# A change to a kernel

A Trainium2 kernel in Tile for eight cores. Each change is traced through the code before it is run; then its result is given, and at the end why.

## The inputs

From the reference program:

~~~python
kernel_name = 'mk_decoder_postln_d1_seqx_r4_3c8a14'
~~~

The reference program's inputs, by name, type and shape, before any split over the cores:

~~~text
x: bfloat16 [16, 128, 256]
ctx_1024: bfloat16 [16, 128, 256]
L0_attn_wq: bfloat16 [16, 256, 16]
L0_attn_bq: bfloat16 [16, 1, 16]
L0_attn_wk: bfloat16 [16, 256, 16]
L0_attn_bk: bfloat16 [16, 1, 16]
L0_attn_wv: bfloat16 [16, 256, 16]
L0_attn_bv: bfloat16 [16, 1, 16]
L0_attn_wo: bfloat16 [256, 256]
L0_attn_bo: bfloat16 [256]
L0_xattn_w: bfloat16 [256]
L0_xattn_u: bfloat16 [256]
L0_ffn_Wg: bfloat16 [8, 256]
L0_ffn_W1: bfloat16 [8, 256, 1024]
L0_ffn_b1: bfloat16 [8, 1024]
L0_ffn_W2: bfloat16 [8, 1024, 256]
L0_ffn_b2: bfloat16 [8, 256]
~~~

## The kernel

This version passes the check below.

~~~python
import math
import concourse.bass as bass
import concourse.tile as tile
from concourse import mybir
F32 = mybir.dt.float32
BF = mybir.dt.bfloat16
ALU = mybir.AluOpType
ACT = mybir.ActivationFunctionType
AX = mybir.AxisListType
P = 128
NB = 2
NE = 8
SPLIT = 3
EPS = 1e-5
def input_shard_spec():
    allc = ("core_a", "core_b", "hbm")
    return {"x": (allc, None, None), "ctx_1024": (allc, None, None)}
def kernel(tc, ins, outs):
    nc = tc.nc
    out = outs[0]
    x, ctx = ins["x"], ins["ctx_1024"]
    wq, wk, wv = ins["L0_attn_wq"], ins["L0_attn_wk"], ins["L0_attn_wv"]
    bq, bk, bv = ins["L0_attn_bq"], ins["L0_attn_bk"], ins["L0_attn_bv"]
    wo, bo = ins["L0_attn_wo"], ins["L0_attn_bo"]
    xw, xu = ins["L0_xattn_w"], ins["L0_xattn_u"]
    Wg, W1, b1, W2, b2 = (ins["L0_ffn_" + k] for k in ("Wg", "W1", "b1", "W2", "b2"))
    with (
        tc.sbuf_pool(name="const", bufs=1) as cp,
        tc.sbuf_pool(name="wts", bufs=1) as wp,
        tc.sbuf_pool(name="work", bufs=1) as sp,
        tc.sbuf_pool(name="gel", bufs=3) as gp,
        tc.psum_pool(name="ps", bufs=1) as pp,
    ):
        def psum(k, shape, dt=F32):
            return pp.tile(shape, dt, name=f"bank{k}", tag=f"bank{k}")
        def sb(shape, dt, name):
            return sp.tile(shape, dt, name=name)
        bqk_row = cp.tile([P, 2, 256], BF, name="bqk_row")
        bvo_row = cp.tile([P, 2, 256], BF, name="bvo_row")
        jt = cp.tile([P, 256], BF, name="jt")
        nhalf = cp.tile([P, 1], F32, name="nhalf")
        e0 = cp.tile([P, P], BF, name="e0")
        ident = cp.tile([P, P], BF, name="ident")
        nident = cp.tile([P, P], BF, name="nident")
        identf = cp.tile([P, P], F32, name="identf")
        for t_, v in ((ident, 1.0), (nident, -1.0), (identf, 1.0)):
            nc.gpsimd.memset(t_[:], 0.0)
            nc.gpsimd.affine_select(out=t_[:], in_=t_[:], compare_op=ALU.not_equal, fill=v,
                                    base=0, pattern=[[-1, P]], channel_multiplier=1)
        x_sb = [sb([P, 256], BF, f"x_sb{b}") for b in range(NB)]
        wq_sb, wk_sb, wv_sb = (sb([P, 16, 2, 16], BF, n) for n in ("wq_sb", "wk_sb", "wv_sb"))
        svB = sb([4, P], BF, "svB")
        ctx_sb = sb([P, NB, 256], BF, "ctx_sb")
        wo_sb = sb([P, 2, 256], BF, "wo_sb")
        w1_sb = [wp.tile([P, 2, 1024], BF, name=f"w1_{e}") for e in range(NE)]
        w2_sb = [wp.tile([P, 8, 256], BF, name=f"w2_{e}") for e in range(NE)]
        wg_sb = sb([NE, 256], BF, "wg_sb")
        b1_sb = sb([64, P], BF, "b1_sb")
        b2_sb = sb([NE, 256], BF, "b2_sb")
        def load_qkv(eng, dst, src):
            eng.dma_start(out=dst[:].rearrange("p h j e -> p h (j e)"), in_=src.rearrange("h (p j) e -> p h (j e)", j=2))
        def setup():
            nc.vector.memset(nhalf[:], -0.5)
            nc.vector.memset(bqk_row[:], 0.0)
            nc.vector.memset(jt[:], 0.0)
            nc.vector.memset(bvo_row[:], 0.0)
            nc.vector.memset(e0[:], 0.0)
            nc.vector.memset(e0[0:1, :], 1.0)
        def loads():
            nc.sync.dma_start(out=x_sb[0][:], in_=x[0])
            load_qkv(nc.scalar, wq_sb, wq)
            nc.sync.dma_start(out=bqk_row[0:1, 0, :], in_=bq.rearrange("h o e -> o (h e)"))
            load_qkv(nc.scalar, wk_sb, wk)
            nc.sync.dma_start(out=bqk_row[0:1, 1, :], in_=bk.rearrange("h o e -> o (h e)"))
            nc.sync.dma_start(out=x_sb[1][:], in_=x[1])
            load_qkv(nc.sync, wv_sb, wv)
            nc.sync.dma_start(out=bvo_row[0:1, 0, :], in_=bv.rearrange("h o e -> o (h e)"))
            nc.sync.dma_start(out=wo_sb[:], in_=wo.rearrange("(c p) i -> p c i", p=P))
            nc.sync.dma_start(out=bvo_row[0:1, 1, :], in_=bo.rearrange("(o d) -> o d", o=1))
            nc.sync.dma_start(out=ctx_sb[:], in_=ctx.rearrange("b t d -> t b d"))
            for e in range(NE):
                nc.sync.dma_start(out=w1_sb[e][:], in_=W1[e].rearrange("(k p) f -> p k f", p=P))
                if e == 0:
                    nc.sync.dma_start(out=b1_sb[:], in_=b1.rearrange("e (f p) -> (e f) p", p=P))
                    nc.sync.dma_start(out=wg_sb[:], in_=Wg[:, :])
                    nc.sync.dma_start(out=b2_sb[:], in_=b2[:, :])
                nc.sync.dma_start(out=w2_sb[e][:], in_=W2[e].rearrange("(f p) d -> p f d", p=P))
        nc.gpsimd.dma_start(out=svB[0:2, :], in_=xw.rearrange("(c p) -> c p", c=2))
        nc.gpsimd.dma_start(out=svB[2:4, :], in_=xu.rearrange("(c p) -> c p", c=2))
        mask = cp.tile([P, 2], F32, name="mask")
        warm = cp.tile([P, 1], F32, name="warm")
        ebase = cp.tile([P, NE], F32, name="ebase")
        nc.gpsimd.memset(ebase[:], math.e)
        v1 = [sb([P, 16, 17], BF, f"v1_{b}") for b in range(NB)]
        for b in range(NB):
            nc.gpsimd.memset(v1[b][:, :, 16:17], 1.0)
        tm1 = cp.tile([P, P], F32, name="tm1")
        nc.gpsimd.iota(tm1[:, 1:P], pattern=[[1, P - 1]], base=0, channel_multiplier=0,
                       allow_small_or_imprecise_dtypes=True)
        nc.gpsimd.memset(tm1[:, 0:1], 0.0)
        As = [sb([P, 2, P], BF, f"As{b}") for b in range(NB)]
        Bs = [sb([P, 2, P], BF, f"Bs{b}") for b in range(NB)]
        st = [sb([P, 9], F32, f"st{i}") for i in range(6)]
        for t_ in As + Bs:
            nc.gpsimd.memset(t_[:, :, 0:2], 0.0)
        for t_ in st:
            nc.gpsimd.memset(t_[:, 6:8], 0.0)
            nc.gpsimd.memset(t_[:, 8:9], 256 * EPS)
        def ln_stats(i, src):
            nc.vector.bn_stats(st[i][:, 0:6], src)
            mv = sb([P, 2], F32, f"mv{i}")
            nc.vector.bn_aggr(mv[:], st[i][:])
            rstd = sb([P, 1], F32, f"rstd{i}")
            nc.gpsimd.tensor_tensor(out=rstd[:], in0=mv[:, 1:2], in1=nhalf[:], op=ALU.pow)
            return mv, rstd
        def ln_apply(ms, src, dst):
            nc.vector.tensor_scalar(out=dst, in0=src, scalar1=ms[0][:, 0:1], scalar2=ms[1][:], op0=ALU.subtract, op1=ALU.mult)
        xT = [sb([P, 2, P], BF, f"xT{b}") for b in range(NB)]
        qT = [sb([P, 2, P], BF, f"qT{b}") for b in range(NB)]
        km = [sb([P, 2, 2, P], BF, f"km{b}") for b in range(NB)]
        m = [sb([P, 16], BF, f"m{b}") for b in range(NB)]
        PT = [sb([P, 4, 4, P], BF, f"PT{b}") for b in range(NB)]
        ps_s, ps_t, ps_o, ps_y, ps_x1, ps_y2, ps_x2 = {}, {}, {}, {}, {}, {}, {}
        x1, x2, lnv = {}, {}, {}
        wq_c = sb([P, 2, 256], BF, "wq_c")
        wk_c = sb([P, 2, 256], BF, "wk_c")
        def junk(n, k, w=256):
            ps = psum(k, [P, 256])
            for _ in range(n):
                nc.tensor.matmul(ps[:, 0:w], lhsT=jt[:, 0:P], rhs=jt[:, 0:w], start=True, stop=True)
        def masks():
            for par in range(2):
                nc.vector.reduce_sum(mask[:, par:par + 1], ident[:].rearrange("p (a b e) -> p b a e", b=2, e=16)[:, par], axis=AX.XY)
        def xpose(b, k):
            ps = psum(k, [P, 2, P], BF)
            for j in range(2):
                nc.tensor.transpose(ps[:, j], x_sb[b][:].rearrange("p (d j) -> p j d", j=2)[:, j], ident[:])
            (nc.scalar.copy if b else nc.vector.tensor_copy)(xT[b][:], ps[:])
        def wcopy(dst, src):
            nc.vector.tensor_copy(dst[:].rearrange("p j (h e) -> p j h e", e=16), src[:].rearrange("p h j e -> p j h e"))
        def proj(b, w_c, i, k):
            ps = psum(k, [P, 2, P])
            for g in range(2):
                gs = slice(g * P, (g + 1) * P)
                for j in range(2):
                    nc.tensor.matmul(ps[:, g], lhsT=w_c[:, j, gs], rhs=xT[b][:, j], start=(j == 0), stop=False)
                nc.tensor.matmul(ps[:, g], lhsT=bqk_row[:, i, gs], rhs=e0[:], start=False, stop=True)
            return ps
        def proj_q(b, k):
            nc.scalar.copy(qT[b][:], proj(b, wq_c, 0, k)[:])
        ps_k = {}
        def proj_k(b, k):
            ps_k[b] = proj(b, wk_c, 1, k)
        def kmask(b, par, act):
            if act:
                nc.scalar.activation(km[b][:, par], ps_k[b][:], ACT.Copy, scale=mask[:, par:par + 1])
            else:
                nc.vector.tensor_scalar(out=km[b][:, par], in0=ps_k[b][:], scalar1=mask[:, par:par + 1], scalar2=None, op0=ALU.mult)
        ps_v = {}
        def proj_v(b, k):
            ps_v[b] = psum(k, [P, 16, 16])
            for j in range(2):
                nc.tensor.matmul(ps_v[b][:], lhsT=xT[b][:, j], rhs=wv_sb[:, :, j, :], start=(j == 0), stop=False)
            nc.tensor.matmul(ps_v[b][:], lhsT=e0[:], rhs=bvo_row[:, 0].rearrange("p (h e) -> p h e", e=16), start=False, stop=True)
        def v_copy(b):
            nc.scalar.copy(v1[b][:, :, 0:16], ps_v[b][:])
        woT = sb([P, 2, 256], BF, "woT")
        ctxT = sb([P, 2, NB, P], BF, "ctxT")
        ed = sb([P, 2, 2], F32, "ed")
        eu = sb([P, 2], F32, "eu")
        tme = sb([P, 2, P], F32, "tme")
        svT = sb([P, 4], F32, "svT")
        ps_wo = {}
        def out_weights(k):
            ps_wo[0] = psum(k, [P, 2, 256], BF)
            for c in range(2):
                for i in range(2):
                    nc.tensor.transpose(ps_wo[0][:, i, c * P:(c + 1) * P], wo_sb[:, c, i * P:(i + 1) * P], ident[:])
        def wo_copy():
            nc.vector.tensor_copy(woT[:], ps_wo[0][:])
        def scan_weights(k):
            ps_sv = psum(k, [P, 4], BF)
            nc.tensor.transpose(ps_sv[:], svB[:], ident[:4, :4])
            nc.vector.tensor_copy(svT[:], ps_sv[:])
        def scan_exps():
            nc.scalar.activation(eu[:], svT[:, 2:4], ACT.Exp)
            nc.scalar.activation(ed[:, 0], svT[:, 0:2], ACT.Exp, scale=-1.0)
            nc.scalar.activation(ed[:, 1], svT[:, 0:2], ACT.Exp)
            for c in range(2):
                nc.gpsimd.tensor_scalar(out=tme[:, c], in0=tm1[:], scalar1=eu[:, c:c + 1], scalar2=None, op0=ALU.mult)
        def ctx_xpose(b, k):
            ps_ct = psum(k, [P, 2, P], BF)
            for c in range(2):
                nc.tensor.transpose(ps_ct[:, c], ctx_sb[:, b, c * P:(c + 1) * P], ident[:])
            nc.scalar.copy(ctxT[:, :, b], ps_ct[:])
        def score(b, r, k):
            rows = slice(32 * r, 32 * r + 32)
            ps_s[b, r] = psum(k, [P, 2, 2, P])
            for g in range(2):
                nc.tensor.matmul(ps_s[b, r][:, g], lhsT=qT[b][rows, g], rhs=km[b][rows, :, g], start=True, stop=True)
        def rowmax(b, r):
            nc.vector.reduce_max(m[b][:, 4 * r:4 * r + 4].rearrange("p (g h) -> p g h", g=2), ps_s[b, r][:], axis=AX.X)
        def score_t(b, r, k):
            rows = slice(32 * r, 32 * r + 32)
            ps_t[b, r] = psum(k, [P, 4, P])
            for i in range(4):
                nc.tensor.matmul(ps_t[b, r][:, i], lhsT=km[b][rows, i % 2, i // 2], rhs=qT[b][rows, i // 2],
                                 start=(i == 0), stop=False, skip_group_check=True)
        def submax(b, r):
            for i in range(4):
                nc.tensor.matmul(ps_t[b, r][:, i], lhsT=m[b][:, 4 * r + i:4 * r + i + 1].to_broadcast([P, P]), rhs=nident[:],
                                 start=False, stop=(i == 3), skip_group_check=True)
            nc.scalar.activation(PT[b][:, r], ps_t[b, r][:], ACT.Exp, scale=0.25)
        def pv(b, r, k):
            if r == 0:
                ps_o[b] = psum(k, [P, 16, 17])
            for i in range(4):
                h = 8 * (i // 2) + 2 * r + i % 2
                nc.tensor.matmul(ps_o[b][:, h], lhsT=PT[b][:, r, i], rhs=v1[b][:, h], start=True, stop=True)
        att, attT = {}, {}
        def normalize(b):
            rs = sb([P, 16, 1], F32, f"rs{b}")
            nc.vector.reciprocal(rs[:], ps_o[b][:, :, 16:17])
            att[b] = sb([P, 16, 16], BF, f"att{b}")
            nc.vector.tensor_tensor(out=att[b][:], in0=ps_o[b][:, :, 0:16], in1=rs[:].to_broadcast([P, 16, 16]), op=ALU.mult)
        def y_init(b, k):
            ps_y[b] = psum(k, [P, 256])
            nc.tensor.matmul(ps_y[b][:], lhsT=ident[:], rhs=x_sb[b][:], start=True, stop=False)
            nc.tensor.matmul(ps_y[b][:], lhsT=e0[:], rhs=bvo_row[:, 1], start=False, stop=False)
        def att_xpose(b, k):
            ps_at = psum(k, [P, 2, P], BF)
            for c in range(2):
                nc.tensor.transpose(ps_at[:, c], att[b][:].rearrange("p h e -> p (h e)")[:, c * P:(c + 1) * P], ident[:])
            attT[b] = sb([P, 2, P], BF, f"attT{b}")
            nc.scalar.copy(attT[b][:], ps_at[:])
        def y_proj(b):
            for c in range(2):
                nc.tensor.matmul(ps_y[b][:], lhsT=attT[b][:, c], rhs=woT[:, c], start=False, stop=(c == 1))
        def ln1_stats(b):
            lnv[b] = ln_stats(b, ps_y[b][:])
        def ln1(b):
            x1[b] = sb([P, 256], F32, f"x1_{b}")
            ln_apply(lnv[b], ps_y[b][:], x1[b][:])
        def x1_xpose(b, k):
            ps_x1[b] = psum(k, [P, 2, P])
            for c in range(2):
                nc.tensor.transpose(ps_x1[b][:, c], x1[b][:, c * P:(c + 1) * P], identf[:])
        EK, ENK, x1T, KV, T1, Y = ([sb([P, 2, P], BF, f"{n}{b}") for b in range(NB)] for n in ("EK", "ENK", "x1T", "KV", "T1_", "Y"))
        def exps(b):
            for c in range(2):
                nc.scalar.activation(ENK[b][:, c], ps_x1[b][:, c], ACT.Exp, scale=-1.0, bias=svT[:, 2 + c:3 + c])
            nc.scalar.activation(EK[b][:], ps_x1[b][:], ACT.Exp)
            nc.gpsimd.tensor_tensor(out=T1[b][:], in0=EK[b][:], in1=tme[:], op=ALU.mult)
        def x1_copy(b):
            nc.scalar.copy(x1T[b][:], ps_x1[b][:])
        def scan(b, dst, i, src, c):
            nc.vector.tensor_tensor_scan(out=dst[b][:, c, 2:P], data0=ed[:, i, c:c + 1].to_broadcast([P, P - 2]),
                                         data1=src[b][:, c, 1:P - 1], initial=0.0, op0=ALU.mult, op1=ALU.add)
        def scan_b(b):
            for c in range(2):
                scan(b, Bs, 1, ENK, c)
        def kv(b):
            nc.vector.tensor_tensor(out=KV[b][:], in0=EK[b][:], in1=ctxT[:, :, b], op=ALU.mult)
            nc.vector.tensor_tensor(out=Y[b][:], in0=KV[b][:], in1=Bs[b][:], op=ALU.mult)
        def scan_a(b):
            for c in range(2):
                scan(b, As, 0, KV, c)
        def y2_part(b, t_, k=None, last=False):
            if k is not None:
                ps_y2[b] = psum(k, [P, 2, P])
            for c in range(2):
                nc.tensor.matmul(ps_y2[b][:, c], lhsT=t_[b][:, c], rhs=ident[:], start=(k is not None and c == 0),
                                 stop=(last and c == 1), skip_group_check=True)
        def ln2_stats(b):
            lnv[b] = ln_stats(2 + b, ps_y2[b][:].rearrange("p c d -> p (c d)"))
        def ln2(b):
            x2[b] = sb([P, 256], BF, f"x2_{b}")
            ln_apply(lnv[b], ps_y2[b][:].rearrange("p c d -> p (c d)"), x2[b][:])
        x2T = [sb([P, 2, P], BF, f"x2T{b}") for b in range(NB)]
        x2TT = sb([P, 2, NB, P], BF, "x2TT")
        def x2_xpose(b, k):
            ps = psum(k, [P, 2, P], BF)
            for c in range(2):
                nc.tensor.transpose(ps[:, c], x2[b][:, c * P:(c + 1) * P], ident[:])
            nc.vector.tensor_copy(x2TT[:, :, b], ps[:])
        wgT = sb([P, 2, NE], BF, "wgT")
        b1T = sb([P, 64], F32, "b1T")
        def ffn_weights(k1, k2):
            ps_wg = psum(k1, [P, 2, NE], BF)
            for c in range(2):
                nc.tensor.transpose(ps_wg[:, c], wg_sb[:, c * P:(c + 1) * P], ident[:NE, :NE])
            nc.vector.tensor_copy(wgT[:], ps_wg[:])
            ps_b1 = psum(k2, [P, 64], BF)
            nc.tensor.transpose(ps_b1[:], b1_sb[:], ident[:64, :64])
            nc.vector.tensor_copy(b1T[:], ps_b1[:])
        G, acc, ge, GT = {}, {}, {}, {}
        def gate1(b, k):
            ps_lg = psum(k, [P, NE])
            for c in range(2):
                nc.tensor.matmul(ps_lg[:], lhsT=x2TT[:, c, b], rhs=wgT[:, c], start=(c == 0), stop=(c == 1))
            mx = sb([P, 1], F32, f"mx{b}")
            nc.vector.reduce_max(mx[:], ps_lg[:], axis=AX.X)
            lg = sb([P, NE], F32, f"lg{b}")
            nc.vector.tensor_scalar(out=lg[:], in0=ps_lg[:], scalar1=mx[:], scalar2=None, op0=ALU.subtract)
            ge[b] = sb([P, NE], F32, f"ge{b}")
            nc.gpsimd.tensor_tensor(out=ge[b][:], in0=ebase[:], in1=lg[:], op=ALU.pow)
        def gate2(b):
            gs = sb([P, 1], F32, f"gs{b}")
            nc.vector.reduce_sum(gs[:], ge[b][:], axis=AX.X)
            nc.vector.reciprocal(gs[:], gs[:])
            G[b] = sb([P, NE], F32, f"G{b}")
            nc.vector.tensor_scalar(out=G[b][:], in0=ge[b][:], scalar1=gs[:], scalar2=None, op0=ALU.mult)
        def gate3(b, k):
            ps_gt = psum(k, [NE, P])
            nc.tensor.transpose(ps_gt[:], G[b][:], identf[:])
            GT[b] = sb([NE, P], BF, f"GT{b}")
            nc.vector.tensor_copy(GT[b][:], ps_gt[:])
        def gate4(b, k):
            ps_b = psum(k, [P, 256])
            nc.tensor.matmul(ps_b[:], lhsT=GT[b][:], rhs=b2_sb[:], start=True, stop=True)
            acc[b] = sb([P, 256], F32, f"acc{b}")
            nc.vector.tensor_tensor(out=acc[b][:], in0=ps_b[:], in1=x2[b][:], op=ALU.add)
        gel, ps_e = {}, {}
        segs = [(e, (0,)) for e in range(SPLIT)] + [(e, (0, 1)) for e in range(SPLIT, NE)] + [(e, (1,)) for e in range(SPLIT)]
        units = [(s, u) for s in range(len(segs)) for u in range(2 * len(segs[s][1]))]
        def fts(s):
            return 4 // len(segs[s][1])
        def up(i):
            s, u = units[i]
            e, bs = segs[s]
            n, w = len(bs), fts(s)
            if u == 0:
                gel[s] = gp.tile([P, 8, n, P], BF, name="gel", tag="gel")
            ps_h = psum(i % 3, [P, w, n, P])
            rhs = x2TT[:] if n == 2 else x2TT[:, :, bs[0]:bs[0] + 1]
            for f in range(w):
                ft = w * u + f
                for k in range(2):
                    nc.tensor.matmul(ps_h[:, f], lhsT=w1_sb[e][:, k, ft * P:(ft + 1) * P], rhs=rhs[:, k], start=(k == 0), stop=(k == 1))
            for f in range(w):
                ft = w * u + f
                nc.scalar.activation(gel[s][:, ft], ps_h[:, f], ACT.Gelu_apprx_tanh, bias=b1T[:, e * 8 + ft:e * 8 + ft + 1])
        def down(i):
            s, u = units[i]
            e, bs = segs[s]
            w = fts(s)
            for j, b in enumerate(bs):
                if u == 0:
                    ps_e[b] = psum(3 + 2 * b + s % 2, [P, 256])
                for ft in range(w * u, w * u + w):
                    nc.tensor.matmul(ps_e[b][:], lhsT=gel[s][:, ft, j], rhs=w2_sb[e][:, ft], start=(ft == 0), stop=(ft == 7))
            if w * u + w == 8:
                for b in bs:
                    nc.vector.scalar_tensor_tensor(out=acc[b][:], in0=ps_e[b][:], scalar=G[b][:, e:e + 1], in1=acc[b][:], op0=ALU.mult, op1=ALU.add)
        def finish(b):
            mine = sb([P, 256], BF, f"mine{b}")
            ln_apply(ln_stats(4 + b, acc[b][:]), acc[b][:], mine[:])
            every = sb([P, 8, 256], BF, f"every{b}")
            with tc.collective(replica_groups=[list(range(8))], shared_outs=[every[:]], sems=1, stream=b) as cc:
                (recv,) = cc.sems
                cc.remote_dma_broadcast_einops(every[:], mine[:], remote_sem=recv, repeat="R p f -> S p R f")
                cc.wait_inc(recv, 16, acquire=[every[:]])
            nc.sync.dma_start(out=out.rearrange("(r b) t d -> b t r d", b=NB)[b], in_=every[:])
        ET = mybir.EngineType
        with tc.manual_schedule(engines={ET.PE, ET.Activation, ET.DVE, ET.SP}):
            setup()
            loads()
            nc.scalar.activation(warm[:], nhalf[:], ACT.Exp)
            junk(8, 3)
            masks()
            xpose(0, 2)
            junk(6, 3)
            wcopy(wq_c, wq_sb)
            proj_q(0, 0)
            wcopy(wk_c, wk_sb)
            proj_k(0, 1)
            kmask(0, 0, False)
            kmask(0, 1, True)
            xpose(1, 2)
            proj_v(0, 7)
            v_copy(0)
            for r in range(4):
                score(0, r, r)
            for r in range(4):
                score_t(0, r, 4 + r)
            rowmax(0, 0)
            submax(0, 0)
            proj_q(1, 0)
            rowmax(0, 1)
            submax(0, 1)
            proj_k(1, 1)
            rowmax(0, 2)
            submax(0, 2)
            out_weights(2)
            rowmax(0, 3)
            submax(0, 3)
            proj_v(1, 3)
            kmask(1, 0, False)
            kmask(1, 1, False)
            wo_copy()
            pv(0, 0, 4)
            pv(0, 1, 4)
            scan_weights(5)
            v_copy(1)
            pv(0, 2, 4)
            for r in range(4):
                score(1, r, r)
            pv(0, 3, 4)
            for r in range(3):
                score_t(1, r, 5 + r)
            rowmax(1, 0)
            submax(1, 0)
            normalize(0)
            att_xpose(0, 0)
            y_init(0, 4)
            rowmax(1, 1)
            y_proj(0)
            submax(1, 1)
            ln1_stats(0)
            score_t(1, 3, 1)
            rowmax(1, 2)
            submax(1, 2)
            scan_exps()
            ctx_xpose(0, 0)
            pv(1, 0, 5)
            pv(1, 1, 5)
            ln1(0)
            x1_xpose(0, 2)
            exps(0)
            rowmax(1, 3)
            submax(1, 3)
            scan_b(0)
            x1_copy(0)
            pv(1, 2, 5)
            kv(0)
            pv(1, 3, 5)
            y_init(1, 3)
            scan_a(0)
            y2_part(0, x1T, 0)
            normalize(1)
            att_xpose(1, 7)
            y2_part(0, T1)
            y2_part(0, Y)
            y2_part(0, As, last=True)
            ln2_stats(0)
            y_proj(1)
            ffn_weights(5, 6)
            ln1_stats(1)
            ctx_xpose(1, 7)
            ln2(0)
            x2_xpose(0, 7)
            ln1(1)
            x1_xpose(1, 1)
            exps(1)
            x1_copy(1)
            extra = {
                0: [lambda: gate1(0, 7), lambda: scan_b(1)],
                1: [lambda: kv(1), lambda: scan_a(1), lambda: gate2(0), lambda: y2_part(1, x1T, 6)],
                2: [lambda: gate3(0, 7), lambda: y2_part(1, T1), lambda: y2_part(1, Y), lambda: y2_part(1, As, last=True),
                    lambda: ln2_stats(1), lambda: gate4(0, 5)],
                3: [lambda: ln2(1)],
                4: [lambda: x2_xpose(1, 7)],
                5: [lambda: gate1(1, 7)],
                9: [lambda: gate2(1)],
                10: [lambda: gate3(1, 7)],
                11: [lambda: gate4(1, 7)],
            }
            n = len(units)
            lag = 2
            done0 = 2 * SPLIT + 4 * (NE - SPLIT)
            for i in range(n + lag):
                if i < n:
                    up(i)
                for f in extra.get(i, []):
                    f()
                if i >= lag:
                    down(i - lag)
                    if i - lag == done0 - 1:
                        finish(0)
            finish(1)
~~~

## The check

Each version is built for the chip and then run in the instruction-level simulator with its race detector on. The run must end, and the outputs must be finite and agree with the reference within bounds. A version can fail by a data race, a semaphore race, a deadlock, NaN or inf, wrong values, a read of memory that it has not written, or a refusal by the build. The simulator fills memory that was never written with NaN and refuses most reads of bytes that still belong to an earlier tile. Tile gives a tile its slot at its first write; tiles of one tag take their slots in the order in which the code first writes them, while other ready work may be reordered; a deadlock over slots is found when the kernel is built.

## Change 1, to the kernel above

~~~diff
--- before.py
+++ after.py
@@ -138,24 +138,27 @@
             (nc.scalar.copy if b else nc.vector.tensor_copy)(xT[b][:], ps[:])
         def wcopy(dst, src):
             nc.vector.tensor_copy(dst[:].rearrange("p j (h e) -> p j h e", e=16), src[:].rearrange("p h j e -> p j h e"))
-        def proj(b, w_c, i, k):
+        def proj(b, w_c, i, g, dst):
+            gs = slice(g * P, (g + 1) * P)
+            for j in range(2):
+                nc.tensor.matmul(dst, lhsT=w_c[:, j, gs], rhs=xT[b][:, j], start=(j == 0), stop=False)
+            nc.tensor.matmul(dst, lhsT=bqk_row[:, i, gs], rhs=e0[:], start=False, stop=True)
+        def proj_q(b, k):
             ps = psum(k, [P, 2, P])
             for g in range(2):
-                gs = slice(g * P, (g + 1) * P)
-                for j in range(2):
-                    nc.tensor.matmul(ps[:, g], lhsT=w_c[:, j, gs], rhs=xT[b][:, j], start=(j == 0), stop=False)
-                nc.tensor.matmul(ps[:, g], lhsT=bqk_row[:, i, gs], rhs=e0[:], start=False, stop=True)
-            return ps
-        def proj_q(b, k):
-            nc.scalar.copy(qT[b][:], proj(b, wq_c, 0, k)[:])
+                proj(b, wq_c, 0, g, ps[:, g])
+            nc.scalar.copy(qT[b][:], ps[:])
         ps_k = {}
-        def proj_k(b, k):
-            ps_k[b] = proj(b, wk_c, 1, k)
-        def kmask(b, par, act):
+        def proj_k(b, g, k):
+            ps_k[b, g] = psum(k, [P, P])
+            proj(b, wk_c, 1, g, ps_k[b, g][:])
+        def kmask(b, g, act):
             if act:
-                nc.scalar.activation(km[b][:, par], ps_k[b][:], ACT.Copy, scale=mask[:, par:par + 1])
+                for par in range(2):
+                    nc.scalar.activation(km[b][:, par, g], ps_k[b, g][:], ACT.Copy, scale=mask[:, par:par + 1])
             else:
-                nc.vector.tensor_scalar(out=km[b][:, par], in0=ps_k[b][:], scalar1=mask[:, par:par + 1], scalar2=None, op0=ALU.mult)
+                nc.vector.tensor_tensor(out=km[b][:, :, g], in0=ps_k[b, g][:].unsqueeze(1).to_broadcast([P, 2, P]),
+                                        in1=mask[:].unsqueeze(2).to_broadcast([P, 2, P]), op=ALU.mult)
         ps_v = {}
         def proj_v(b, k):
             ps_v[b] = psum(k, [P, 16, 16])
@@ -219,10 +222,8 @@
                 nc.tensor.matmul(ps_o[b][:, h], lhsT=PT[b][:, r, i], rhs=v1[b][:, h], start=True, stop=True)
         att, attT = {}, {}
         def normalize(b):
-            rs = sb([P, 16, 1], F32, f"rs{b}")
-            nc.vector.reciprocal(rs[:], ps_o[b][:, :, 16:17])
             att[b] = sb([P, 16, 16], BF, f"att{b}")
-            nc.vector.tensor_tensor(out=att[b][:], in0=ps_o[b][:, :, 0:16], in1=rs[:].to_broadcast([P, 16, 16]), op=ALU.mult)
+            nc.vector.tensor_tensor(out=att[b][:], in0=ps_o[b][:, :, 0:16], in1=ps_o[b][:, :, 16:17].to_broadcast([P, 16, 16]), op=ALU.divide)
         def y_init(b, k):
             ps_y[b] = psum(k, [P, 256])
             nc.tensor.matmul(ps_y[b][:], lhsT=ident[:], rhs=x_sb[b][:], start=True, stop=False)
@@ -252,7 +253,7 @@
             nc.scalar.activation(EK[b][:], ps_x1[b][:], ACT.Exp)
             nc.gpsimd.tensor_tensor(out=T1[b][:], in0=EK[b][:], in1=tme[:], op=ALU.mult)
         def x1_copy(b):
-            nc.scalar.copy(x1T[b][:], ps_x1[b][:])
+            (nc.vector.tensor_copy if b else nc.scalar.copy)(x1T[b][:], ps_x1[b][:])
         def scan(b, dst, i, src, c):
             nc.vector.tensor_tensor_scan(out=dst[b][:, c, 2:P], data0=ed[:, i, c:c + 1].to_broadcast([P, P - 2]),
                                          data1=src[b][:, c, 1:P - 1], initial=0.0, op0=ALU.mult, op1=ALU.add)
@@ -318,8 +319,7 @@
         def gate4(b, k):
             ps_b = psum(k, [P, 256])
             nc.tensor.matmul(ps_b[:], lhsT=GT[b][:], rhs=b2_sb[:], start=True, stop=True)
-            acc[b] = sb([P, 256], F32, f"acc{b}")
-            nc.vector.tensor_tensor(out=acc[b][:], in0=ps_b[:], in1=x2[b][:], op=ALU.add)
+            nc.vector.tensor_tensor(out=acc[b][:], in0=ps_b[:], in1=acc[b][:], op=ALU.add)
         gel, ps_e = {}, {}
         segs = [(e, (0,)) for e in range(SPLIT)] + [(e, (0, 1)) for e in range(SPLIT, NE)] + [(e, (1,)) for e in range(SPLIT)]
         units = [(s, u) for s in range(len(segs)) for u in range(2 * len(segs[s][1]))]
@@ -351,7 +351,10 @@
                     nc.tensor.matmul(ps_e[b][:], lhsT=gel[s][:, ft, j], rhs=w2_sb[e][:, ft], start=(ft == 0), stop=(ft == 7))
             if w * u + w == 8:
                 for b in bs:
-                    nc.vector.scalar_tensor_tensor(out=acc[b][:], in0=ps_e[b][:], scalar=G[b][:, e:e + 1], in1=acc[b][:], op0=ALU.mult, op1=ALU.add)
+                    prev = acc.get(b, x2[b])
+                    if b not in acc:
+                        acc[b] = sb([P, 256], F32, f"acc{b}")
+                    nc.vector.scalar_tensor_tensor(out=acc[b][:], in0=ps_e[b][:], scalar=G[b][:, e:e + 1], in1=prev[:], op0=ALU.mult, op1=ALU.add)
         def finish(b):
             mine = sb([P, 256], BF, f"mine{b}")
             ln_apply(ln_stats(4 + b, acc[b][:]), acc[b][:], mine[:])
@@ -366,14 +369,15 @@
             setup()
             loads()
             nc.scalar.activation(warm[:], nhalf[:], ACT.Exp)
-            junk(8, 3)
+            junk(7, 6)
             masks()
             xpose(0, 2)
-            junk(6, 3)
+            junk(5, 6)
             wcopy(wq_c, wq_sb)
             proj_q(0, 0)
             wcopy(wk_c, wk_sb)
-            proj_k(0, 1)
+            proj_k(0, 0, 1)
+            proj_k(0, 1, 3)
             kmask(0, 0, False)
             kmask(0, 1, True)
             xpose(1, 2)
@@ -388,82 +392,86 @@
             proj_q(1, 0)
             rowmax(0, 1)
             submax(0, 1)
-            proj_k(1, 1)
+            proj_k(1, 0, 1)
             rowmax(0, 2)
+            pv(0, 0, 4)
             submax(0, 2)
-            out_weights(2)
+            proj_k(1, 1, 2)
             rowmax(0, 3)
+            pv(0, 1, 4)
             submax(0, 3)
-            proj_v(1, 3)
             kmask(1, 0, False)
             kmask(1, 1, False)
+            out_weights(3)
             wo_copy()
-            pv(0, 0, 4)
-            pv(0, 1, 4)
-            scan_weights(5)
+            pv(0, 2, 4)
+            proj_v(1, 5)
             v_copy(1)
-            pv(0, 2, 4)
+            pv(0, 3, 4)
+            normalize(0)
             for r in range(4):
                 score(1, r, r)
-            pv(0, 3, 4)
+            rowmax(1, 0)
+            scan_weights(6)
             for r in range(3):
                 score_t(1, r, 5 + r)
-            rowmax(1, 0)
+            att_xpose(0, 4)
+            y_init(0, 0)
             submax(1, 0)
-            normalize(0)
-            att_xpose(0, 0)
-            y_init(0, 4)
+            y_proj(0)
             rowmax(1, 1)
-            y_proj(0)
+            ln1_stats(0)
+            scan_exps()
+            ctx_xpose(0, 4)
             submax(1, 1)
-            ln1_stats(0)
+            rowmax(1, 2)
+            pv(1, 0, 5)
             score_t(1, 3, 1)
-            rowmax(1, 2)
             submax(1, 2)
-            scan_exps()
-            ctx_xpose(0, 0)
-            pv(1, 0, 5)
             pv(1, 1, 5)
             ln1(0)
+            rowmax(1, 3)
             x1_xpose(0, 2)
+            submax(1, 3)
             exps(0)
-            rowmax(1, 3)
-            submax(1, 3)
             scan_b(0)
             x1_copy(0)
             pv(1, 2, 5)
             kv(0)
             pv(1, 3, 5)
             y_init(1, 3)
+            normalize(1)
+            att_xpose(1, 7)
             scan_a(0)
             y2_part(0, x1T, 0)
-            normalize(1)
-            att_xpose(1, 7)
+            y_proj(1)
             y2_part(0, T1)
             y2_part(0, Y)
             y2_part(0, As, last=True)
+            ln1_stats(1)
             ln2_stats(0)
-            y_proj(1)
+            ctx_xpose(1, 7)
             ffn_weights(5, 6)
-            ln1_stats(1)
-            ctx_xpose(1, 7)
-            ln2(0)
-            x2_xpose(0, 7)
             ln1(1)
             x1_xpose(1, 1)
             exps(1)
+            ln2(0)
+            junk(2, 2)
+            x2_xpose(0, 7)
+            gate1(0, 7)
+            scan_b(1)
             x1_copy(1)
+            kv(1)
+            scan_a(1)
             extra = {
-                0: [lambda: gate1(0, 7), lambda: scan_b(1)],
-                1: [lambda: kv(1), lambda: scan_a(1), lambda: gate2(0), lambda: y2_part(1, x1T, 6)],
-                2: [lambda: gate3(0, 7), lambda: y2_part(1, T1), lambda: y2_part(1, Y), lambda: y2_part(1, As, last=True),
-                    lambda: ln2_stats(1), lambda: gate4(0, 5)],
-                3: [lambda: ln2(1)],
-                4: [lambda: x2_xpose(1, 7)],
-                5: [lambda: gate1(1, 7)],
-                9: [lambda: gate2(1)],
-                10: [lambda: gate3(1, 7)],
-                11: [lambda: gate4(1, 7)],
+                2: [lambda: y2_part(1, x1T, 6), lambda: y2_part(1, T1), lambda: y2_part(1, Y), lambda: y2_part(1, As, last=True),
+                    lambda: ln2_stats(1), lambda: gate2(0), lambda: ln2(1)],
+                4: [lambda: gate3(0, 7)],
+                5: [lambda: x2_xpose(1, 7), lambda: gate1(1, 7)],
+                6: [lambda: gate4(0, 5)],
+                8: [lambda: gate2(1)],
+                9: [lambda: gate3(1, 7)],
+                12: [lambda: gate4(1, 7)],
             }
             n = len(units)
             lag = 2
~~~

### Trace

1. The hunks in the diff's order.
   - `proj` now fills a given `dst` for one g. `proj_q` keeps one [P, 2, P] tile.
   - `proj_k` takes one [P, P] bank per g, and `ps_k` is keyed (b, g).
   - `kmask` works per g. Its vector form is a `tensor_tensor` over broadcast views of PSUM and `mask`.
   - `normalize` drops `rs` and divides `ps_o` by its own column 16.
   - `x1_copy(1)` moves to Vector.
   - `gate4` adds into an existing `acc`, and `down` creates `acc` from `x2`.
   - The schedule moves many calls and banks. The junk calls go to bank 6, and `junk(2, 2)` is new.
   - `extra` is regrouped.

2. Projection shapes. For g=1, `gs` is 128:256. `proj_k(0, 1, 3)` writes a [128, 128] fp32 tile, 512 bytes of bank 3. It is three matmuls: start on j=0, accumulate on j=1, then the bias row with stop. No second group is open in that bank. In `proj_q` the g=0 group stops before g=1 starts in bank 0, and the second start clears bits only, so the finished g=0 data stays. This part is sound.

3. Does `kmask` write everything that scores read? The output `km[b][:, :, g]` is [128, 2, 128]. in0 is [128, 1, 128] broadcast to [128, 2, 128], and in1 is `mask` [128, 2, 1] broadcast along the last axis. Element (p, par, t) is K·mask[p, par], as before. One input is PSUM and one is SBUF, and the output is bf16 in SBUF. The call with act=True runs par 0 and 1 on Scalar for g=1. All four (par, g) blocks are written before `score(0, 0, 0)`.

4. `normalize`. The new line is `in0=ps_o[b][:, :, 0:16], in1=ps_o[b][:, :, 16:17].to_broadcast([P, 16, 16]), op=ALU.divide` on `nc.vector`. Where do the two inputs live? `ps_o[b] = psum(k, [P, 16, 17])` comes from `pp`, the PSUM pool, so both are tensor inputs from PSUM. The removed `rs` was an SBUF tile, so the old instruction had one PSUM input.

   The Trainium skill's PSUM page allows a VectorE instruction at most one tensor input from PSUM; given two, trn2 reads the second as zeros with no error. Is in1 exempt as a pointer scalar? That exemption covers a [P, 1] scalar operand. Here in1 is a [128, 16, 16] stepped view passed to `tensor_tensor`, with 16 different values per partition, so it is a tensor stream.

   The operand pair therefore breaks a hardware rule. On the chip the divisor would be read as zeros. Whether the builder stops it is not in the printed lines. A builder that checks operands has the two memory spaces plainly in front of it.

5. Bank order around batch 0, with every tag at one buffer.
   - Bank 4 holds `score_t(0, 0)`, read by the exp in `submax(0, 0)`, which is written before `pv(0, 0, 4)`.
   - `proj_k(1, 0, 1)` follows `rowmax(0, 1)`, and `proj_k(1, 1, 2)` follows `rowmax(0, 2)`.
   - `out_weights(3)` follows `rowmax(0, 3)`.
   - `proj_v(1, 5)` follows the exp of `submax(0, 1)`.
   
   Each waited reader is issued earlier on its own queue, so no cycle appears here.

6. Batch 1 scores. `score(1, r, r)` takes bank 0 after the qT copy, banks 1 and 2 after the two kmasks, and bank 3 after `wo_copy`. `scan_weights(6)` is read by its copy before `score_t(1, 1, 6)`. `att_xpose(0, 4)` needs `normalize(0)` to release bank 4, which is written several calls earlier. `y_init(0, 0)` follows `rowmax(1, 0)`. `ctx_xpose(0, 4)` follows the attT copy. `pv(1, 0, 5)` follows `submax(1, 0)`, and `score_t(1, 3, 1)` follows `rowmax(1, 1)`.

7. Later banks.
   - `x1_xpose(0, 2)` follows `rowmax(1, 2)`, and `y_init(1, 3)` follows `rowmax(1, 3)`.
   - `att_xpose(1, 7)` follows `submax(1, 2)`.
   - `y2_part(0, x1T, 0)` follows `ln1(0)`.
   - `ffn_weights(5, 6)` follows `normalize(1)` and `submax(1, 1)`.
   - `x1_xpose(1, 1)` follows `submax(1, 3)`.
   - `junk(2, 2)` follows `x1_copy(0)` and has no reader to wait for.

   Slots do not deadlock.

8. Is `acc` defined when `gate4` adds? Segments 0 to 2 are batch 0 only with two units each, so units 0 to 5. `down(1)` runs at i=3 and creates `acc[0]` from `x2[0]`; `G[0]` came from `gate2(0)` at i=2. `gate4(0, 5)` at i=6 finds it.

   For batch 1, segment 3 is units 6 to 9, and `down(9)` at i=11 creates `acc[1]`; `gate2(1)` ran at 8 and `ln2(1)` at 2. `gate4(1, 7)` runs at 12. `acc.get(b, x2[b])` evaluates `x2[b]` each time, which exists by then. The final sum is x2 + bias + expert terms, as before.

9. Loop banks. `up(0)` to `up(2)` take banks 0 to 2 after `ln2(0)`, `x1_copy(1)` and the junk. `down(0)` at i=2 takes bank 3 after `ln1(1)`. Segment 3 gives batch 1 bank 3+2+1=6, after `ln2_stats(1)` and `ln2(1)` at i=2. Segment 4 takes bank 5 after `gate4(0, 5)`. `x2_xpose(1, 7)` at i=5 writes `x2TT[:, :, 1]` before `up(6)`, the first unit to read both batches. `gate3(0, 7)` at 4 precedes it on bank 7. Nothing is read unwritten.

10. Moved reads. `exps(0)` needs `svT` and `tme`; `scan_weights` and `scan_exps` stand earlier. `kv(1)` needs `ctxT` for b=1, written by `ctx_xpose(1, 7)` before it. `gate1(0, 7)` needs `wgT` from `ffn_weights`. All are written first.

11. Weighing. The schedule, banks, accumulators and masks hold. One fault is certain on every schedule: `normalize` streams two PSUM tensors into one Vector instruction. The likely first event is refusal at the build for an illegal operand pair. A pass needs both the build and the simulator to ignore the rule.

Verdict before the run: the build refuses it (chance of passing: 24 in 100).

### Result

The version was refused by the build.

~~~text
AssertionError: tensor_tensor: in0 and in1 cannot both be in PSUM; an instruction reads at most one non-scalar input from PSUM (copy one to SBUF first)
~~~

## Trying a fix

Step 4 found this fault. The message's `in0` and `in1` are `ps_o[b][:, :, 0:16]` and the broadcast column 16 in `normalize`, both in PSUM. A repair must put the divisor in SBUF; restoring `rs` with its reciprocal and multiply does that using instructions the passing kernel already held.

~~~diff
--- before.py
+++ after.py
@@ -224,5 +224,7 @@
         def normalize(b):
             att[b] = sb([P, 16, 16], BF, f"att{b}")
-            nc.vector.tensor_tensor(out=att[b][:], in0=ps_o[b][:, :, 0:16], in1=ps_o[b][:, :, 16:17].to_broadcast([P, 16, 16]), op=ALU.divide)
+            rs = sb([P, 16, 1], F32, f"rs{b}")
+            nc.vector.reciprocal(rs[:], ps_o[b][:, :, 16:17])
+            nc.vector.tensor_tensor(out=att[b][:], in0=ps_o[b][:, :, 0:16], in1=rs[:].to_broadcast([P, 16, 16]), op=ALU.mult)
         def y_init(b, k):
             ps_y[b] = psum(k, [P, 256])
~~~

The reciprocal reads one PSUM input, and the multiply reads PSUM and SBUF, so the refusal should go. The two `rs` tiles cost 64 bytes per partition each, as in the passing kernel. `kmask` and `gate4` each have one SBUF input. The remaining risk is a fault hidden by the early stop, in the moved banks or in the creation of `acc`; recounting their readers shows no cycle and no unwritten read. Chance of passing: 88 in 100.

The patched version passed the check.

The pass shows no fault that the check can find in the rest of the change, outside `normalize`; it used the simulator, and the patched version was not run on a chip. The patch cures the fault by taking the divisor from SBUF. It gives up one part of the change, the single divide without `rs`; every other hunk stays. The divisor need not be the input that moves, as the text before the run had it: the rule asks only that one of the two inputs be outside PSUM, so a copy of columns 0 to 15 would meet it too.

## Why change 1 failed

The deciding rule is the limit of one non-scalar PSUM input per Vector instruction. The message states it, and the Trainium skill's PSUM page gives the same limit for VectorE. Before the change, `rs` protected these lines: the reciprocal read column 16 as its only PSUM input and left the result in SBUF for the multiply. Folding both into one divide removed that SBUF operand.

On a chip. The build refuses this version, so no program exists and nothing reaches a chip.

The trace in hindsight. The forecast was right. Step 4 decided it: it placed both operands in `pp`, cited the one-PSUM-input limit and ruled out the pointer-scalar exemption by counting sixteen values per partition.

Step 4 left open whether the builder enforces the limit, and step 11 kept a fallback in which the version builds; the assertion settles both. The patched version differs from the failing one only in `normalize`, so the regrouped banks, the per-g `kmask`, the late creation of `acc` and the moved calls, covered in steps 2, 3 and 5 to 10, passed the check there. The trace named no second fault, and none showed.

To carry over. When a change folds a Vector reciprocal and multiply into one divide, check which memory each tensor input now comes from: the removed temporary may have been the SBUF copy that kept the instruction to a single PSUM input.
